# A change to a kernel

A Trainium2 kernel in Tile for eight cores. Each change is traced through the code before it is run; then its result is given, and at the end why.

## The inputs

From the reference program:

~~~python
kernel_name = 'mk_flamingo_gated_d1_seqx_r8_c3ecbb'
~~~

The reference program's inputs, by name, type and shape, before any split over the cores:

~~~text
x: bfloat16 [16, 256, 128]
ctx_512: bfloat16 [16, 64, 64]
g_xattn: bfloat16 [1]
g_ffn: bfloat16 [1]
L0_xattn_Wk: bfloat16 [128, 128]
L0_xattn_bk: bfloat16 [128]
L0_xattn_Wq: bfloat16 [128, 128]
L0_xattn_bq: bfloat16 [128]
L0_xattn_Wv: bfloat16 [128, 128]
L0_xattn_bv: bfloat16 [128]
L0_xattn_Wck: bfloat16 [64, 128]
L0_xattn_bck: bfloat16 [128]
L0_xattn_Wcq: bfloat16 [128, 128]
L0_xattn_bcq: bfloat16 [128]
L0_xattn_Wcv: bfloat16 [64, 128]
L0_xattn_bcv: bfloat16 [128]
L0_xattn_Wp: bfloat16 [128, 128]
L0_xattn_bp: bfloat16 [128]
L0_ffn_gate_w: bfloat16 [16, 128]
L0_ffn_w1: bfloat16 [16, 64, 128]
L0_ffn_w3: bfloat16 [16, 64, 128]
L0_ffn_w2: bfloat16 [16, 128, 64]
L0_ffn_sw1: bfloat16 [64, 128]
L0_ffn_sw3: bfloat16 [64, 128]
L0_ffn_sw2: bfloat16 [128, 64]
~~~

## The kernel

This version passes the check below.

~~~python
from contextlib import ExitStack
from concourse import mybir
from concourse.libnrt import CoreAddress
from concourse.replica_groups import get_dma_mask_from_physical, logical_to_physical_core_id
BF = mybir.dt.bfloat16
F32 = mybir.dt.float32
AF = mybir.ActivationFunctionType
OP = mybir.AluOpType
AX = mybir.AxisListType
ET = mybir.EngineType
SCALE = float(1.0 / 8.0 ** 0.5)
UNITS = [(0, 0), (0, 1), (1, 1), (1, 0)]
def input_shard_spec():
    eight = ("core_a", "core_b", "hbm")
    return {"x": (eight, None, None), "ctx_512": (eight, None, None)}
def kernel(tc, ins, outs):
    nc = tc.nc
    out = outs[0]
    X = {k.replace("L0_xattn_", "").replace("L0_ffn_", ""): v for k, v in ins.items()}
    with ExitStack() as es:
        cst = es.enter_context(tc.sbuf_pool(name="cst", bufs=1))
        wrk = es.enter_context(tc.sbuf_pool(name="wrk", bufs=2))
        pS = es.enter_context(tc.psum_pool(name="pS", bufs=2))
        pB = es.enter_context(tc.psum_pool(name="pB", bufs=1))
        def ct(shape, dt, name):
            return cst.tile(shape, dt, name=name, tag=name)
        def spair(dt=F32, n=512):
            return pS.tile([128, 2, n], dt, name="S", tag="S")
        def bank(dt=F32, n=512):
            return pB.tile([128, n], dt, name="bk", tag="bk", bufs=2)
        xp = ct([128, 2, 2, 128], BF, "xp")
        xv = X["x"][:, :, :].rearrange("b (w p) c -> p b w c", w=2)
        W = {n: ct([64 if n in ("Wck", "Wcv") else 128, 128], BF, "t" + n)
             for n in ("Wq", "Wk", "Wv", "Wcq", "Wck", "Wcv", "Wp")}
        ctxn = ct([128, 64], BF, "ctxn")
        bcol = ct([128, 4], BF, "bcol")
        gcol = ct([128, 2], BF, "gcol")
        bprow = ct([1, 128], BF, "bprow")
        gn = ct([16, 128], BF, "gn")
        w1n = ct([128, 9, 128], BF, "w1n")
        w3n = ct([128, 9, 128], BF, "w3n")
        w2n = ct([128, 17, 64], BF, "w2n")
        def ldw(q, n):
            q.dma_start(out=W[n][:], in_=X[n][:, :])
        nc.sync.dma_start(out=xp[:, 0], in_=xv[:, 0])
        ldw(nc.scalar, "Wk")
        nc.sync.dma_start(out=ctxn[:], in_=X["ctx_512"][:, :, :].flatten_outer_dims())
        ldw(nc.scalar, "Wq")
        nc.scalar.preload_act_table_set("natural_log_exp_and_others")
        ldw(nc.sync, "Wck")
        ldw(nc.sync, "Wcq")
        nc.sync.dma_start(out=xp[:, 1], in_=xv[:, 1])
        ldw(nc.sync, "Wv")
        ldw(nc.sync, "Wcv")
        nc.sync.dma_start(out=w3n[:, 0:8, :], in_=X["w3"][:, :, :].rearrange("e (q g) d -> (e q) g d", g=8))
        ldw(nc.sync, "Wp")
        nc.sync.dma_start(out=bprow[:], in_=X["bp"][:].unsqueeze(0))
        nc.sync.dma_start(out=w3n[0:64, 8, :], in_=X["sw3"][:, :])
        nc.sync.dma_start(out=gn[:], in_=X["gate_w"][:, :])
        nc.sync.dma_start(out=w1n[:, 0:8, :], in_=X["w1"][:, :, :].rearrange("e (q g) d -> (e q) g d", g=8))
        nc.sync.dma_start(out=w1n[0:64, 8, :], in_=X["sw1"][:, :])
        nc.sync.dma_start(out=w2n[:, 0:16, :], in_=X["w2"][:, :, :].rearrange("e d h -> d e h"))
        nc.sync.dma_start(out=w2n[:, 16, :], in_=X["sw2"][:, :])
        ident = ct([128, 128], BF, "ident")
        epst = ct([128, 2], F32, "epst")
        QM = ct([128, 2, 4, 256], BF, "QM")
        QC = ct([128, 2, 4, 256], BF, "QC")
        VB = ct([128, 2, 4, 8, 18], BF, "VB")
        VC = ct([128, 2, 8, 18], BF, "VC")
        tri = ct([128, 64], BF, "tri")
        ones1 = ct([1, 128], BF, "ones1")
        NP = 4
        P = [ct([128, 2, 512], BF, f"P{k}") for k in range(NP)]
        PC = [ct([128, 2, 512], BF, f"PC{k}") for k in range(2)]
        hm = ct([128, 4], F32, "hm")
        w2T = ct([128, 9, 128], BF, "w2T")
        nc.gpsimd.memset(ident[:], 1.0)
        nc.gpsimd.affine_select(out=ident[:], in_=ident[:], pattern=[[1, 128]], compare_op=OP.is_equal,
                                fill=0.0, base=0, channel_multiplier=-1)
        nc.vector.memset(epst[:, 0:1], 1e-5)
        nc.vector.memset(epst[:, 1:2], -0.5)
        nc.vector.memset(QM[:, 0], 0.0)
        nc.vector.memset(QC[:, 0], 0.0)
        nc.vector.reduce_sum(
            out=hm[:], in_=ident[:].rearrange("p (i j d) -> p j i d", j=4, d=8), axis=AX.XY)
        for i, n in ((0, "bq"), (1, "bcq")):
            nc.gpsimd.dma_start(out=bcol[:, i:i + 1], in_=X[n][:].unsqueeze(1))
        nc.gpsimd.memset(tri[:], 1.0)
        for h in range(2):
            nc.gpsimd.affine_select(out=tri[64 * h:64 * h + 64, :], in_=tri[64 * h:64 * h + 64, :], pattern=[[1, 64]],
                                    compare_op=OP.is_ge, fill=0.0, base=0, channel_multiplier=-1)
        nc.gpsimd.memset(VB[:, 0], 0.0)
        nc.gpsimd.memset(VC[:], 0.0)
        for h in range(2):
            sl = slice(64 * h, 64 * h + 64)
            nc.gpsimd.memset(VB[sl, 0, :, :, 9 * h + 8:9 * h + 9], 1.0)
            nc.gpsimd.memset(VC[sl, :, :, 9 * h + 8:9 * h + 9], 1.0)
        for k in range(NP):
            nc.gpsimd.memset(P[k][:, :, 0:64], 0.0)
        def late_consts():
            nc.gpsimd.memset(QM[:, 1], 0.0)
            nc.gpsimd.memset(QC[:, 1], 0.0)
            nc.gpsimd.memset(VB[:, 1], 0.0)
            for h in range(2):
                sl = slice(64 * h, 64 * h + 64)
                nc.gpsimd.memset(VB[sl, 1, :, :, 9 * h + 8:9 * h + 9], 1.0)
            for i, n in ((2, "bv"), (3, "bcv")):
                nc.gpsimd.dma_start(out=bcol[:, i:i + 1], in_=X[n][:].unsqueeze(1))
            nc.gpsimd.dma_start(out=gcol[:, 0:1], in_=X["g_xattn"][:].unsqueeze(0).broadcast_to([128, 1]))
            nc.gpsimd.dma_start(out=gcol[:, 1:2], in_=X["g_ffn"][:].unsqueeze(0).broadcast_to([128, 1]))
            nc.gpsimd.memset(ones1[:], 1.0)
            nc.gpsimd.memset(w1n[64:128, 8, :], 0.0)
            nc.gpsimd.memset(w3n[64:128, 8, :], 0.0)
            nc.gpsimd.memset(w2T[64:128, 8, :], 0.0)
        def stats(mv, w, src, tag):
            st = wrk.tile([128, 6], F32, name="st" + tag, tag="st")
            nc.vector.bn_stats(out=st[:], in_=src)
            nc.vector.bn_aggr(out=mv[:, w, :], in_=st[:])
        def rstd_pool(rs, var):
            nc.gpsimd.tensor_scalar(out=rs, in0=var, scalar1=epst[:, 0:1], scalar2=None, op0=OP.add)
            nc.gpsimd.tensor_tensor(out=rs, in0=rs, in1=epst[:, 1:2].broadcast_to(list(rs.shape)), op=OP.pow)
        def norm(dst, src, mean, rs):
            nc.vector.tensor_scalar(out=dst, in0=src, scalar1=mean, scalar2=rs, op0=OP.subtract, op1=OP.mult)
        xn = ct([128, 2, 2, 128], BF, "xn")
        xnT = ct([128, 2, 256], BF, "xnT")
        ctxT = ct([64, 128], BF, "ctxT")
        kT = ct([128, 2, 256], BF, "kT")
        qT = ct([128, 2, 2, 256], BF, "qT")
        kcT = ct([128, 128], BF, "kcT")
        KP = [ct([128, 2, 4, 2, 64], BF, f"KP{s}") for s in range(2)]
        KC = [ct([128, 2, 2, 64], BF, f"KC{s}") for s in range(2)]
        bcf = ct([128, 4], F32, "bcf")
        mvA = ct([128, 2, 2, 2], F32, "mvA")
        rsA = ct([128, 2, 2], F32, "rsA")
        def ln1_stats(b):
            for w in range(2):
                stats(mvA[:, b], w, xp[:, b, w, :], "a")
        def ln1_norm(b):
            for w in range(2):
                norm(xn[:, b, w, :], xp[:, b, w, :], mvA[:, b, w, 0:1], rsA[:, b, w:w + 1])
        def ln1_T(b):
            t = bank(BF, 1024)
            for w in range(2):
                nc.tensor.transpose(t[:, w * 128:w * 128 + 128], xn[:, b, w, :], ident[:])
            nc.vector.tensor_copy(xnT[:, b, :], t[:, 0:256])
        def kmask(b, s, eng):
            for h in range(2):
                eng.tensor_scalar(out=KP[s][:, b, :, h, :], in0=kT[:, b, :].rearrange("c (m k) -> c m k", k=64),
                                  scalar1=hm[:, 2 * s + h:2 * s + h + 1], scalar2=None, op0=OP.mult)
        def vproj(b):
            t = bank()
            for a in range(2):
                nc.tensor.matmul(t[:, a * 128:a * 128 + 128], lhsT=xnT[:, b, a * 128:a * 128 + 128], rhs=W["Wv"][:],
                                 start=True, stop=True)
            for h in range(2):
                for o in range(2):
                    src = t[64 * o:64 * o + 64, 0:256].rearrange("k (a p e d) -> k a p e d", a=2, e=2, d=8)[:, :, :, h, :]
                    dst = VB[64 * h:64 * h + 64, b].rearrange("k (a o) p e -> k a o p e", o=2)[:, :, o, :, 9 * h:9 * h + 8]
                    nc.vector.tensor_copy(dst, src)
        def vcproj():
            t = bank()
            nc.tensor.matmul(t[:, 0:128], lhsT=ctxT[:], rhs=W["Wcv"][:], start=True, stop=True)
            for h in range(2):
                for b in range(2):
                    src = t[64 * b:64 * b + 64, 0:128].rearrange("k (p e d) -> k p e d", e=2, d=8)[:, :, h, :]
                    nc.vector.tensor_copy(VC[64 * h:64 * h + 64, b, :, 9 * h:9 * h + 8], src)
        def qsplit(dst, src, b, engs):
            for i in range(4):
                rs = slice(32 * i, 32 * i + 32)
                engs[i].tensor_copy(dst[rs, b, i, :], src[rs, :])
        nctr = [0]
        class Item:
            pass
        def mk_item(u, kind, prs):
            it = Item()
            it.u, it.kind, it.prs = u, kind, prs
            return it
        def scores(it):
            b, qt = UNITS[it.u]
            q0 = 128 * qt
            S = it.S = spair()
            if it.kind == "C":
                it.P = PC[b]
                for pr in range(8):
                    i, s = pr // 2, pr % 2
                    nc.tensor.matmul(S[:, pr // 4, (pr % 4) * 128:(pr % 4) * 128 + 128],
                                     lhsT=KC[s][:, b].rearrange("c h k -> c (h k)"),
                                     rhs=QC[:, b, i, q0:q0 + 128], start=True, stop=True)
                nc.scalar.activation(out=it.P[:], in_=S[:], func=AF.Exp, scale=SCALE)
                return
            it.P = P[nctr[0] % NP]
            nctr[0] += 1
            if it.kind == "B":
                blocks = [(0, 64, 1, 64), (64, 128, 0, 0)]
                n = 320
            else:
                blocks = [(0, 64, 3, 192), (64, 128, 2, 128), (192, 128, 1, 128), (320, 128, 0, 128)]
                n = 448
            for x, pr in enumerate(it.prs):
                i, s = pr // 2, pr % 2
                for (c0, w, m, qa) in blocks:
                    nc.tensor.matmul(S[:, x, c0:c0 + w], lhsT=KP[s][:, b, m].rearrange("c h k -> c (h k)"),
                                     rhs=QM[:, b, i, qa:qa + w], start=True, stop=True)
                if it.kind == "B":
                    nc.tensor.matmul(S[:, x, 192:320], lhsT=KC[s][:, b].rearrange("c h k -> c (h k)"),
                                     rhs=QC[:, b, i, q0:q0 + 128], start=True, stop=True)
            nc.scalar.activation(out=it.P[:, :, 64:64 + n], in_=S[:, :, 0:n], func=AF.Exp, scale=SCALE)
        def mask(it, eng):
            if it.kind == "C":
                return
            mv_ = it.P[:, :, 64:192].rearrange("p i (a q) -> p i a q", q=64)
            eng.tensor_tensor(out=mv_, in0=mv_, in1=tri[:].unsqueeze(1).unsqueeze(1).broadcast_to([128, 2, 2, 64]),
                              op=OP.mult)
        Yt = {}
        def pv(it):
            b, qt = UNITS[it.u]
            if it.u not in Yt:
                Yt[it.u] = pB.tile([128, 2, 8, 18], F32, name="Y", tag="Y", bufs=1)
            Y = Yt[it.u]
            Pk = it.P
            if it.kind == "C":
                for pr in range(8):
                    nc.tensor.matmul(Y[:, 1, pr, :], lhsT=Pk[:, pr // 4, (pr % 4) * 128:(pr % 4) * 128 + 128],
                                     rhs=VC[:, b, pr, :], start=True, stop=True)
                return
            ms = [1, 0] if it.kind == "B" else [3, 2, 1, 0]
            for x, pr in enumerate(it.prs):
                for j, m in enumerate(ms):
                    nc.tensor.matmul(Y[:, 0, pr, :], lhsT=Pk[:, x, 128 * j:128 * j + 128], rhs=VB[:, b, m, pr, :],
                                     start=j == 0, stop=j == len(ms) - 1)
                if it.kind == "B":
                    nc.tensor.matmul(Y[:, 1, pr, :], lhsT=Pk[:, x, 256:384], rhs=VC[:, b, pr, :], start=True, stop=True)
        tg = ct([128, 2], F32, "tg")
        Wps = ct([128, 128], BF, "Wps")
        brow = ct([1, 128], BF, "brow")
        bvc = ct([128, 1], BF, "bvc")
        w1T = ct([128, 9, 128], BF, "w1T")
        w3T = ct([128, 9, 128], BF, "w3T")
        gT = ct([128, 16], BF, "gT")
        def gates():
            nc.scalar.activation(out=tg[:], in_=gcol[:], func=AF.Exp, scale=2.0)
            nc.vector.tensor_scalar(out=tg[:], in0=tg[:], scalar1=1.0, scalar2=None, op0=OP.add)
            nc.vector.reciprocal(tg[:], tg[:])
            nc.vector.tensor_scalar(out=tg[:], in0=tg[:], scalar1=-2.0, scalar2=1.0, op0=OP.mult, op1=OP.add)
            nc.vector.tensor_scalar(out=Wps[:], in0=W["Wp"][:], scalar1=tg[:, 0:1], scalar2=None, op0=OP.mult)
            nc.vector.tensor_tensor(out=bvc[:], in0=bcol[:, 2:3], in1=bcol[:, 3:4], op=OP.add)
        def bias_row():
            t = bank()
            nc.tensor.matmul(t[0:1, 0:128], lhsT=bvc[:], rhs=Wps[:], start=True, stop=True)
            nc.vector.scalar_tensor_tensor(out=brow[:], in0=bprow[:], scalar=tg[0:1, 0:1], in1=t[0:1, 0:128],
                                           op0=OP.mult, op1=OP.add)
        def wT(src, dst, g0, n):
            t = bank(BF, 1024)
            for g in range(n):
                nc.tensor.transpose(t[:, g * 128:g * 128 + 128], src[:, g0 + g, :], ident[:])
            nc.vector.tensor_copy(dst[:, g0:g0 + n, :].rearrange("p g c -> p (g c)"), t[:, 0:n * 128])
        def gTprep():
            t = bank(BF, 1024)
            nc.tensor.transpose(t[:, 0:16], gn[:], ident[0:16, 0:16])
            nc.vector.tensor_copy(gT[:], t[:, 0:16])
        def w2prep(part):
            t = bank(BF, 1024)
            if part < 2:
                w2v = w2n[:, 0:16, :].rearrange("d e (q g) -> d g e q", g=8)
                for g in range(4):
                    nc.tensor.transpose(t[:, g * 128:g * 128 + 128], w2v[:, 4 * part + g, :, :], ident[:])
                nc.vector.tensor_scalar(out=w2T[:, 4 * part:4 * part + 4, :].rearrange("p g c -> p (g c)"),
                                        in0=t[:, 0:512], scalar1=tg[:, 1:2], scalar2=None, op0=OP.mult)
            else:
                nc.tensor.transpose(t[0:64, 0:128], w2n[:, 16, :], ident[:])
                nc.vector.tensor_scalar(out=w2T[0:64, 8, :], in0=t[0:64, 0:128], scalar1=tg[0:64, 1:2], scalar2=None,
                                        op0=OP.mult)
        x1 = pB.tile([128, 4, 128], F32, name="x1", tag="x1", bufs=1)
        res = ct([128, 4, 128], BF, "res")
        def chain(u, last):
            b, qt = UNITS[u]
            Y = Yt[u]
            rc = wrk.tile([128, 2, 16], F32, name="rc", tag="rc")
            yn = wrk.tile([128, 2, 128], BF, name="yn", tag="yn")
            yv = Y[:].rearrange("p s a (e d) -> p s (a e) d", d=9)
            nc.vector.reciprocal(rc[:], yv[:, :, :, 8])
            nc.vector.tensor_tensor(out=yn[:].rearrange("p s (h d) -> p s h d", d=8), in0=yv[:, :, :, 0:8],
                                    in1=rc[:].unsqueeze(3).broadcast_to([128, 2, 16, 8]), op=OP.mult)
            xo = x1[:, u, :]
            nc.tensor.matmul(xo, lhsT=ident[:], rhs=xp[:, b, qt, :], start=u == 0, stop=False, skip_group_check=True)
            nc.tensor.matmul(xo, lhsT=ones1[:], rhs=brow[:], start=False, stop=False, skip_group_check=True)
            yield
            t = bank()
            for s in range(2):
                nc.tensor.matmul(t[:, 0:128], lhsT=yn[:, s, :], rhs=ident[:], start=s == 0, stop=s == 1)
            yT = wrk.tile([128, 128], BF, name="yT", tag="yT")
            nc.vector.tensor_copy(yT[:], t[:, 0:128])
            yield
            nc.tensor.matmul(xo, lhsT=yT[:], rhs=Wps[:], start=False, stop=False, skip_group_check=True)
            mv = wrk.tile([128, 1, 2], F32, name="mv", tag="mv")
            rs = wrk.tile([128, 1], F32, name="rs", tag="rs")
            stats(mv, 0, xo, "b")
            rstd_pool(rs[:], mv[:, 0, 1:2])
            x2 = wrk.tile([128, 128], BF, name="x2", tag="x2")
            norm(x2[:], xo, mv[:, 0, 0:1], rs[:])
            yield
            t = bank(BF, 1024)
            nc.tensor.transpose(t[:, 0:128], x2[:], ident[:])
            x2T = ct([128, 128], BF, f"x2T{u}")
            nc.vector.tensor_copy(x2T[:], t[:, 0:128])
            yield
            lg = bank()
            nc.tensor.matmul(lg[:, 0:16], lhsT=x2T[:], rhs=gT[:], start=True, stop=True)
            m8 = wrk.tile([128, 8], F32, name="m8", tag="m8")
            sh = wrk.tile([128, 16], F32, name="sh", tag="sh")
            ex = wrk.tile([128, 16], F32, name="ex", tag="ex")
            th = wrk.tile([128, 16], F32, name="th", tag="th")
            sm = wrk.tile([128, 1], F32, name="sm", tag="sm")
            nc.vector.max(out=m8[:], in_=lg[:, 0:16])
            nc.vector.tensor_scalar(out=sh[:], in0=lg[:, 0:16], scalar1=m8[:, 0:1], scalar2=None, op0=OP.subtract)
            if not last:
                nc.scalar.activation(out=ex[:], in_=sh[:], func=AF.Exp)
            else:
                den = wrk.tile([128, 16], F32, name="den", tag="den")
                nc.scalar.activation(out=ex[:], in_=sh[:], func=AF.Tanh, scale=0.5)
                nc.vector.tensor_scalar(out=den[:], in0=ex[:], scalar1=-1.0, scalar2=1.0, op0=OP.mult, op1=OP.add)
                nc.vector.reciprocal(den[:], den[:])
                nc.vector.scalar_tensor_tensor(out=ex[:], in0=ex[:], scalar=1.0, in1=den[:], op0=OP.add, op1=OP.mult)
            yield
            nc.vector.scalar_tensor_tensor(out=th[:], in0=lg[:, 0:16], scalar=m8[:, 3:4], in1=ex[:], op0=OP.is_ge,
                                           op1=OP.mult, accum_out=sm[:])
            nc.vector.reciprocal(sm[:], sm[:])
            cmb = wrk.tile([128, 16, 8], BF, name="cmb", tag="cmb")
            nc.vector.tensor_scalar(out=cmb[:], in0=th[:].unsqueeze(2).broadcast_to([128, 16, 8]), scalar1=sm[:],
                                    scalar2=None, op0=OP.mult)
            yield
            t = bank()
            nc.tensor.matmul(t[:, 0:128], lhsT=cmb[:].rearrange("p e r -> p (e r)"), rhs=ident[:], start=True, stop=True)
            cB = ct([128, 128], BF, f"cB{u}")
            nc.vector.tensor_copy(cB[:], t[:, 0:128])
            yield
            h3 = [bank(), bank()]
            uu = ct([128, 9, 128], BF, f"uu{u}")
            for k in range(2):
                for g in range(4):
                    nc.tensor.matmul(h3[k][:, g * 128:g * 128 + 128], lhsT=w3T[:, 4 * k + g, :], rhs=x2T[:],
                                     start=True, stop=True)
                nc.vector.tensor_tensor(out=uu[:, 4 * k:4 * k + 4, :], in0=h3[k][:].rearrange("p (g t) -> p g t", g=4),
                                        in1=cB[:].unsqueeze(1).broadcast_to([128, 4, 128]), op=OP.mult)
                if not last:
                    yield
            t = bank()
            nc.tensor.matmul(t[:, 0:128], lhsT=w3T[:, 8, :], rhs=x2T[:], start=True, stop=True)
            nc.vector.tensor_copy(uu[:, 8, :], t[:, 0:128])
            done[u] = (x2T, uu)
            yield
        done = {}
        sil = {}
        def moe_h1(u):
            x2T, uu = done[u]
            S = spair()
            for g in range(8):
                nc.tensor.matmul(S[:, g // 4, (g % 4) * 128:(g % 4) * 128 + 128], lhsT=w1T[:, g, :], rhs=x2T[:],
                                 start=True, stop=True)
            t = bank()
            nc.tensor.matmul(t[:, 0:128], lhsT=w1T[:, 8, :], rhs=x2T[:], start=True, stop=True)
            sl = wrk.tile([128, 9, 128], BF, name="sil", tag="sil")
            nc.scalar.activation(out=sl[:, 0:8, :].rearrange("p (b g) c -> p b (g c)", b=2), in_=S[:], func=AF.Silu)
            nc.scalar.activation(out=sl[:, 8, :], in_=t[:, 0:128], func=AF.Silu)
            sil[u] = sl
        def moe_out(u, eng):
            x2T, uu = done[u]
            act = wrk.tile([128, 9, 128], BF, name="act", tag="act")
            for g0, n in ((0, 4), (4, 5)):
                eng.tensor_tensor(out=act[:, g0:g0 + n, :], in0=uu[:, g0:g0 + n, :], in1=sil[u][:, g0:g0 + n, :],
                                  op=OP.mult)
                for g in range(g0, g0 + n):
                    nc.tensor.matmul(x1[:, u, :], lhsT=act[:, g, :], rhs=w2T[:, g, :], start=False, stop=g == 8,
                                     skip_group_check=True)
            nc.vector.tensor_copy(res[:, u, :], x1[:, u, :])
        ev0 = ct([128, 8, 3, 128], BF, "ev0")
        ev1 = ct([128, 8, 128], BF, "ev1")
        t = bank(BF, 1024)
        nc.tensor.transpose(t[0:64, 0:128], ctxn[:], ident[:])
        ln1_stats(0)
        nc.scalar.activation(out=rsA[:, 0], in_=mvA[:, 0, :, 1], func=AF.Ln, bias=epst[:, 0:1])
        nc.scalar.activation(out=rsA[:, 0], in_=rsA[:, 0], func=AF.Exp, scale=-0.5)
        nc.vector.tensor_copy(ctxT[:], t[0:64, 0:128])
        ln1_norm(0)
        t = bank()
        nc.tensor.matmul(t[:, 0:128], lhsT=W["Wck"][:], rhs=ctxT[:], start=True, stop=True)
        nc.scalar.copy(kcT[:], t[:, 0:128])
        ln1_T(0)
        nc.vector.tensor_copy(bcf[:, 0:2], bcol[:, 0:2])
        for s in range(2):
            for h in range(2):
                nc.gpsimd.tensor_scalar(out=KC[s][:, :, h, :], in0=kcT[:].rearrange("c (b k) -> c b k", k=64),
                                        scalar1=hm[:, 2 * s + h:2 * s + h + 1], scalar2=None, op0=OP.mult)
        t = spair()
        tq = spair()
        nc.tensor.matmul(t[:, 0, 0:256], lhsT=W["Wk"][:], rhs=xnT[:, 0, :], start=True, stop=True)
        nc.tensor.matmul(tq[:, 0, 0:256], lhsT=W["Wq"][:], rhs=xnT[:, 0, :], start=True, stop=True)
        nc.tensor.matmul(tq[:, 1, 0:256], lhsT=W["Wcq"][:], rhs=xnT[:, 0, :], start=True, stop=True)
        nc.vector.tensor_copy(kT[:, 0, :], t[:, 0, 0:256])
        def qev(j, i, eng):
            r = slice(32 * i, 32 * i + 32)
            dst = (QM, QC)[j]
            if eng is nc.scalar:
                nc.scalar.activation(out=dst[r, 0, i, :], in_=tq[r, j, 0:256], func=AF.Identity, bias=bcf[r, j:j + 1])
            else:
                eng.tensor_scalar(out=dst[r, 0, i, :], in0=tq[r, j, 0:256], scalar1=bcf[r, j:j + 1], scalar2=None,
                                  op0=OP.add)
        qev(0, 0, nc.scalar)
        qev(1, 0, nc.scalar)
        kmask(0, 0, nc.vector)
        kmask(0, 1, nc.vector)
        qev(0, 1, nc.scalar)
        qev(1, 1, nc.vector)
        qev(0, 2, nc.vector)
        qev(1, 2, nc.vector)
        qev(0, 3, nc.vector)
        qev(1, 3, nc.vector)
        def proj1():
            t = bank()
            nc.tensor.matmul(t[:, 0:256], lhsT=W["Wk"][:], rhs=xnT[:, 1, :], start=True, stop=True)
            nc.vector.tensor_copy(kT[:, 1, :], t[:, 0:256])
            kmask(1, 0, nc.vector)
            kmask(1, 1, nc.vector)
        def proj1q():
            t = bank()
            for j, n in enumerate(("Wq", "Wcq")):
                nc.tensor.matmul(t[:, j * 256:j * 256 + 256], lhsT=W[n][:], rhs=xnT[:, 1, :], start=True, stop=True)
                nc.vector.tensor_scalar(out=qT[:, 1, j, :], in0=t[:, j * 256:j * 256 + 256], scalar1=bcf[:, j:j + 1],
                                        scalar2=None, op0=OP.add)
            for j, dst in enumerate((QC, QM)):
                qsplit(dst, qT[:, 1, 1 - j, :], 1, [nc.vector] * 4)
        items = []
        for u, (b, qt) in enumerate(UNITS):
            if qt == 0:
                items += [mk_item(u, "B", (2 * k, 2 * k + 1)) for k in range(4)]
            else:
                items += [mk_item(u, "C", ())] + [mk_item(u, "A", (2 * k, 2 * k + 1)) for k in range(4)]
        fill = {
            0: [lambda: vproj(0), vcproj, lambda: ln1_stats(1), lambda: rstd_pool(rsA[:, 1], mvA[:, 1, :, 1]), late_consts],
            1: [lambda: ln1_norm(1)],
            2: [lambda: ln1_T(1)],
            3: [proj1, lambda: vproj(1)],
            4: [gates, proj1q],
            5: [bias_row, lambda: wT(w3n, w3T, 0, 4)],
            6: [gTprep, lambda: wT(w3n, w3T, 4, 5)],
        }
        chains = []
        chain_at = {6: 0, 11: 1, 16: 2}
        later = [lambda: wT(w1n, w1T, 0, 4), lambda: wT(w1n, w1T, 4, 5), lambda: w2prep(0), lambda: w2prep(1),
                 lambda: w2prep(2)]
        with tc.collective(replica_groups=[list(range(8))], shared_outs=[ev0[:], ev1[:]], sems=2) as cc:
            for k, it in enumerate(items):
                scores(it)
                mask(it, nc.gpsimd)
                for f in fill.get(k, []):
                    f()
                for c in chains:
                    next(c, None)
                if k >= 9 and later:
                    later.pop(0)()
                if k >= 2:
                    pv(items[k - 2])
                if k - 2 in (3, 8, 13):
                    c = chain({3: 0, 8: 1, 13: 2}[k - 2], False)
                    next(c)
                    chains.append(c)
            pv(items[-2])
            pv(items[-1])
            for c in chains:
                for _ in c:
                    pass
            for f in later:
                f()
            c3 = chain(3, True)
            next(c3)
            moe_h1(0)
            next(c3)
            next(c3)
            moe_h1(1)
            next(c3)
            moe_out(0, nc.gpsimd)
            next(c3)
            moe_h1(2)
            next(c3)
            moe_out(1, nc.gpsimd)
            next(c3)
            moe_out(2, nc.gpsimd)
            for _ in c3:
                pass
            moe_h1(3)
            ov = out[:, :, :].rearrange("(r b) (w p) c -> p b w r c", b=2, w=2)
            def send(idx):
                src = (res[:, 0:3, :], res[:, 3, :])[idx]
                dst = (ev0, ev1)[idx]
                for arm in tc.SwitchCoreId([ET.Pool, ET.SP]):
                    r = arm.logical % 8
                    base = arm.logical - r
                    ph = [logical_to_physical_core_id(base + k, arm.node_id_4) for k in range(8)]
                    if r != 0:
                        tgt = CoreAddress.from_physical(ph[0])
                        cc.remote_dma(dst[:, r], src, remote_sem=cc.sems[idx],
                                      pid=tgt.pnc, routing_id=tgt.rid,
                                      dma_engine_mask=get_dma_mask_from_physical(ph[r], ph[0]))
                    else:
                        for x, u in enumerate(((0, 1, 2), (3,))[idx]):
                            b, qt = UNITS[u]
                            nc.sync.dma_start(out=ov[:, b, qt, 0], in_=res[:, u, :])
                        if idx == 0:
                            cc.wait_entry_barrier(synchronizes=[ev0[:], ev1[:]])
                        tot = sum(bin(get_dma_mask_from_physical(ph[k], ph[0])).count("1") for k in range(1, 8))
                        cc.wait_inc(cc.sems[idx], tot, acquire=[dst[:]])
                        for x, u in enumerate(((0, 1, 2), (3,))[idx]):
                            b, qt = UNITS[u]
                            src1 = ev0[:, 1:8, x, :] if idx == 0 else ev1[:, 1:8, :]
                            nc.sync.dma_start(out=ov[:, b, qt, 1:8], in_=src1)
            send(0)
            moe_out(3, nc.vector)
            send(1)
~~~

## The check

Each version is built for the chip and then run in the instruction-level simulator with its race detector on. The run must end, and the outputs must be finite and agree with the reference within bounds. A version can fail by a data race, a semaphore race, a deadlock, NaN or inf, wrong values, a read of memory that it has not written, or a refusal by the build. The simulator fills memory that was never written with NaN and refuses most reads of bytes that still belong to an earlier tile. Tile gives a tile its slot at its first write; tiles of one tag take their slots in the order in which the code first writes them, while other ready work may be reordered; a deadlock over slots is found when the kernel is built.

## Change 1, to the kernel above

~~~diff
--- before.py
+++ after.py
@@ -18,6 +18,7 @@
     out = outs[0]
     X = {k.replace("L0_xattn_", "").replace("L0_ffn_", ""): v for k, v in ins.items()}
     with ExitStack() as es:
+        es.enter_context(tc.manual_schedule())
         cst = es.enter_context(tc.sbuf_pool(name="cst", bufs=1))
         wrk = es.enter_context(tc.sbuf_pool(name="wrk", bufs=2))
         pS = es.enter_context(tc.psum_pool(name="pS", bufs=2))
@@ -35,6 +36,7 @@
         ctxn = ct([128, 64], BF, "ctxn")
         bcol = ct([128, 4], BF, "bcol")
         gcol = ct([128, 2], BF, "gcol")
+        brow2 = ct([1, 2, 128], BF, "brow2")
         bprow = ct([1, 128], BF, "bprow")
         gn = ct([16, 128], BF, "gn")
         w1n = ct([128, 9, 128], BF, "w1n")
@@ -45,16 +47,22 @@
         nc.sync.dma_start(out=xp[:, 0], in_=xv[:, 0])
         ldw(nc.scalar, "Wk")
         nc.sync.dma_start(out=ctxn[:], in_=X["ctx_512"][:, :, :].flatten_outer_dims())
-        ldw(nc.scalar, "Wq")
         nc.scalar.preload_act_table_set("natural_log_exp_and_others")
         ldw(nc.sync, "Wck")
+        ldw(nc.sync, "Wq")
+        nc.sync.dma_start(out=brow2[:, 0, :], in_=X["bq"][:].unsqueeze(0))
         ldw(nc.sync, "Wcq")
+        nc.sync.dma_start(out=brow2[:, 1, :], in_=X["bcq"][:].unsqueeze(0))
         nc.sync.dma_start(out=xp[:, 1], in_=xv[:, 1])
         ldw(nc.sync, "Wv")
         ldw(nc.sync, "Wcv")
+        ldw(nc.sync, "Wp")
+        nc.sync.dma_start(out=gcol[:, 0:1], in_=X["g_xattn"][:].unsqueeze(0).broadcast_to([128, 1]))
+        nc.sync.dma_start(out=gcol[:, 1:2], in_=X["g_ffn"][:].unsqueeze(0).broadcast_to([128, 1]))
+        for i, n in ((2, "bv"), (3, "bcv")):
+            nc.sync.dma_start(out=bcol[:, i:i + 1], in_=X[n][:].unsqueeze(1))
+        nc.sync.dma_start(out=bprow[:], in_=X["bp"][:].unsqueeze(0))
         nc.sync.dma_start(out=w3n[:, 0:8, :], in_=X["w3"][:, :, :].rearrange("e (q g) d -> (e q) g d", g=8))
-        ldw(nc.sync, "Wp")
-        nc.sync.dma_start(out=bprow[:], in_=X["bp"][:].unsqueeze(0))
         nc.sync.dma_start(out=w3n[0:64, 8, :], in_=X["sw3"][:, :])
         nc.sync.dma_start(out=gn[:], in_=X["gate_w"][:, :])
         nc.sync.dma_start(out=w1n[:, 0:8, :], in_=X["w1"][:, :, :].rearrange("e (q g) d -> (e q) g d", g=8))
@@ -63,12 +71,11 @@
         nc.sync.dma_start(out=w2n[:, 16, :], in_=X["sw2"][:, :])
         ident = ct([128, 128], BF, "ident")
         epst = ct([128, 2], F32, "epst")
-        QM = ct([128, 2, 4, 256], BF, "QM")
-        QC = ct([128, 2, 4, 256], BF, "QC")
+        QQ = ct([128, 2, 4, 2, 256], BF, "QQ")
         VB = ct([128, 2, 4, 8, 18], BF, "VB")
         VC = ct([128, 2, 8, 18], BF, "VC")
         tri = ct([128, 64], BF, "tri")
-        ones1 = ct([1, 128], BF, "ones1")
+        ones1 = ct([1, 256], BF, "ones1")
         NP = 4
         P = [ct([128, 2, 512], BF, f"P{k}") for k in range(NP)]
         PC = [ct([128, 2, 512], BF, f"PC{k}") for k in range(2)]
@@ -79,45 +86,30 @@
                                 fill=0.0, base=0, channel_multiplier=-1)
         nc.vector.memset(epst[:, 0:1], 1e-5)
         nc.vector.memset(epst[:, 1:2], -0.5)
-        nc.vector.memset(QM[:, 0], 0.0)
-        nc.vector.memset(QC[:, 0], 0.0)
-        nc.vector.reduce_sum(
-            out=hm[:], in_=ident[:].rearrange("p (i j d) -> p j i d", j=4, d=8), axis=AX.XY)
-        for i, n in ((0, "bq"), (1, "bcq")):
-            nc.gpsimd.dma_start(out=bcol[:, i:i + 1], in_=X[n][:].unsqueeze(1))
+        nc.vector.memset(ones1[:], 1.0)
+        nc.vector.memset(QQ[:, 0], 0.0)
+        nc.vector.memset(QQ[:, 1], 0.0)
+        nc.gpsimd.memset(VB[:], 0.0)
+        nc.gpsimd.memset(VC[:], 0.0)
+        for h in range(2):
+            sl = slice(64 * h, 64 * h + 64)
+            nc.gpsimd.memset(VB[sl, :, :, :, 9 * h + 8:9 * h + 9], 1.0)
+            nc.gpsimd.memset(VC[sl, :, :, 9 * h + 8:9 * h + 9], 1.0)
         nc.gpsimd.memset(tri[:], 1.0)
         for h in range(2):
             nc.gpsimd.affine_select(out=tri[64 * h:64 * h + 64, :], in_=tri[64 * h:64 * h + 64, :], pattern=[[1, 64]],
                                     compare_op=OP.is_ge, fill=0.0, base=0, channel_multiplier=-1)
-        nc.gpsimd.memset(VB[:, 0], 0.0)
-        nc.gpsimd.memset(VC[:], 0.0)
-        for h in range(2):
-            sl = slice(64 * h, 64 * h + 64)
-            nc.gpsimd.memset(VB[sl, 0, :, :, 9 * h + 8:9 * h + 9], 1.0)
-            nc.gpsimd.memset(VC[sl, :, :, 9 * h + 8:9 * h + 9], 1.0)
         for k in range(NP):
             nc.gpsimd.memset(P[k][:, :, 0:64], 0.0)
-        def late_consts():
-            nc.gpsimd.memset(QM[:, 1], 0.0)
-            nc.gpsimd.memset(QC[:, 1], 0.0)
-            nc.gpsimd.memset(VB[:, 1], 0.0)
-            for h in range(2):
-                sl = slice(64 * h, 64 * h + 64)
-                nc.gpsimd.memset(VB[sl, 1, :, :, 9 * h + 8:9 * h + 9], 1.0)
-            for i, n in ((2, "bv"), (3, "bcv")):
-                nc.gpsimd.dma_start(out=bcol[:, i:i + 1], in_=X[n][:].unsqueeze(1))
-            nc.gpsimd.dma_start(out=gcol[:, 0:1], in_=X["g_xattn"][:].unsqueeze(0).broadcast_to([128, 1]))
-            nc.gpsimd.dma_start(out=gcol[:, 1:2], in_=X["g_ffn"][:].unsqueeze(0).broadcast_to([128, 1]))
-            nc.gpsimd.memset(ones1[:], 1.0)
-            nc.gpsimd.memset(w1n[64:128, 8, :], 0.0)
-            nc.gpsimd.memset(w3n[64:128, 8, :], 0.0)
-            nc.gpsimd.memset(w2T[64:128, 8, :], 0.0)
+        nc.gpsimd.memset(w1n[64:128, 8, :], 0.0)
+        nc.gpsimd.memset(w3n[64:128, 8, :], 0.0)
+        nc.gpsimd.memset(w2T[64:128, 8, :], 0.0)
         def stats(mv, w, src, tag):
             st = wrk.tile([128, 6], F32, name="st" + tag, tag="st")
             nc.vector.bn_stats(out=st[:], in_=src)
             nc.vector.bn_aggr(out=mv[:, w, :], in_=st[:])
         def rstd_pool(rs, var):
-            nc.gpsimd.tensor_scalar(out=rs, in0=var, scalar1=epst[:, 0:1], scalar2=None, op0=OP.add)
+            nc.vector.tensor_scalar(out=rs, in0=var, scalar1=1e-5, scalar2=None, op0=OP.add)
             nc.gpsimd.tensor_tensor(out=rs, in0=rs, in1=epst[:, 1:2].broadcast_to(list(rs.shape)), op=OP.pow)
         def norm(dst, src, mean, rs):
             nc.vector.tensor_scalar(out=dst, in0=src, scalar1=mean, scalar2=rs, op0=OP.subtract, op1=OP.mult)
@@ -125,11 +117,9 @@
         xnT = ct([128, 2, 256], BF, "xnT")
         ctxT = ct([64, 128], BF, "ctxT")
         kT = ct([128, 2, 256], BF, "kT")
-        qT = ct([128, 2, 2, 256], BF, "qT")
-        kcT = ct([128, 128], BF, "kcT")
+        qT = ct([128, 512], BF, "qT")
         KP = [ct([128, 2, 4, 2, 64], BF, f"KP{s}") for s in range(2)]
         KC = [ct([128, 2, 2, 64], BF, f"KC{s}") for s in range(2)]
-        bcf = ct([128, 4], F32, "bcf")
         mvA = ct([128, 2, 2, 2], F32, "mvA")
         rsA = ct([128, 2, 2], F32, "rsA")
         def ln1_stats(b):
@@ -164,10 +154,16 @@
                 for b in range(2):
                     src = t[64 * b:64 * b + 64, 0:128].rearrange("k (p e d) -> k p e d", e=2, d=8)[:, :, h, :]
                     nc.vector.tensor_copy(VC[64 * h:64 * h + 64, b, :, 9 * h:9 * h + 8], src)
-        def qsplit(dst, src, b, engs):
-            for i in range(4):
-                rs = slice(32 * i, 32 * i + 32)
-                engs[i].tensor_copy(dst[rs, b, i, :], src[rs, :])
+        def qproj(b):
+            t = bank()
+            for j, n in enumerate(("Wq", "Wcq")):
+                o = t[:, 256 * j:256 * j + 256]
+                nc.tensor.matmul(o, lhsT=W[n][:], rhs=xnT[:, b, :], start=True, stop=False)
+                nc.tensor.matmul(o, lhsT=brow2[:, j, :], rhs=ones1[:], start=False, stop=True)
+            return t
+        def qgroup(b, i):
+            r = slice(32 * i, 32 * i + 32)
+            return r, QQ[r, b, i].rearrange("p j q -> p (j q)")
         nctr = [0]
         class Item:
             pass
@@ -185,7 +181,7 @@
                     i, s = pr // 2, pr % 2
                     nc.tensor.matmul(S[:, pr // 4, (pr % 4) * 128:(pr % 4) * 128 + 128],
                                      lhsT=KC[s][:, b].rearrange("c h k -> c (h k)"),
-                                     rhs=QC[:, b, i, q0:q0 + 128], start=True, stop=True)
+                                     rhs=QQ[:, b, i, 1, q0:q0 + 128], start=True, stop=True)
                 nc.scalar.activation(out=it.P[:], in_=S[:], func=AF.Exp, scale=SCALE)
                 return
             it.P = P[nctr[0] % NP]
@@ -200,10 +196,10 @@
                 i, s = pr // 2, pr % 2
                 for (c0, w, m, qa) in blocks:
                     nc.tensor.matmul(S[:, x, c0:c0 + w], lhsT=KP[s][:, b, m].rearrange("c h k -> c (h k)"),
-                                     rhs=QM[:, b, i, qa:qa + w], start=True, stop=True)
+                                     rhs=QQ[:, b, i, 0, qa:qa + w], start=True, stop=True)
                 if it.kind == "B":
                     nc.tensor.matmul(S[:, x, 192:320], lhsT=KC[s][:, b].rearrange("c h k -> c (h k)"),
-                                     rhs=QC[:, b, i, q0:q0 + 128], start=True, stop=True)
+                                     rhs=QQ[:, b, i, 1, q0:q0 + 128], start=True, stop=True)
             nc.scalar.activation(out=it.P[:, :, 64:64 + n], in_=S[:, :, 0:n], func=AF.Exp, scale=SCALE)
         def mask(it, eng):
             if it.kind == "C":
@@ -283,7 +279,7 @@
                                     in1=rc[:].unsqueeze(3).broadcast_to([128, 2, 16, 8]), op=OP.mult)
             xo = x1[:, u, :]
             nc.tensor.matmul(xo, lhsT=ident[:], rhs=xp[:, b, qt, :], start=u == 0, stop=False, skip_group_check=True)
-            nc.tensor.matmul(xo, lhsT=ones1[:], rhs=brow[:], start=False, stop=False, skip_group_check=True)
+            nc.tensor.matmul(xo, lhsT=ones1[:, 0:128], rhs=brow[:], start=False, stop=False, skip_group_check=True)
             yield
             t = bank()
             for s in range(2):
@@ -313,7 +309,7 @@
             sm = wrk.tile([128, 1], F32, name="sm", tag="sm")
             nc.vector.max(out=m8[:], in_=lg[:, 0:16])
             nc.vector.tensor_scalar(out=sh[:], in0=lg[:, 0:16], scalar1=m8[:, 0:1], scalar2=None, op0=OP.subtract)
-            if not last:
+            if u < 2:
                 nc.scalar.activation(out=ex[:], in_=sh[:], func=AF.Exp)
             else:
                 den = wrk.tile([128, 16], F32, name="den", tag="den")
@@ -375,118 +371,114 @@
             nc.vector.tensor_copy(res[:, u, :], x1[:, u, :])
         ev0 = ct([128, 8, 3, 128], BF, "ev0")
         ev1 = ct([128, 8, 128], BF, "ev1")
+        items = []
+        for u, (b, qt) in enumerate(UNITS):
+            if qt == 0:
+                items += [mk_item(u, "B", (2 * k, 2 * k + 1)) for k in range(4)]
+            else:
+                items += [mk_item(u, "C", ())] + [mk_item(u, "A", (2 * k, 2 * k + 1)) for k in range(4)]
         t = bank(BF, 1024)
         nc.tensor.transpose(t[0:64, 0:128], ctxn[:], ident[:])
         ln1_stats(0)
         nc.scalar.activation(out=rsA[:, 0], in_=mvA[:, 0, :, 1], func=AF.Ln, bias=epst[:, 0:1])
         nc.scalar.activation(out=rsA[:, 0], in_=rsA[:, 0], func=AF.Exp, scale=-0.5)
         nc.vector.tensor_copy(ctxT[:], t[0:64, 0:128])
+        nc.vector.reduce_sum(
+            out=hm[:], in_=ident[:].rearrange("p (i j d) -> p j i d", j=4, d=8), axis=AX.XY)
         ln1_norm(0)
-        t = bank()
-        nc.tensor.matmul(t[:, 0:128], lhsT=W["Wck"][:], rhs=ctxT[:], start=True, stop=True)
-        nc.scalar.copy(kcT[:], t[:, 0:128])
-        ln1_T(0)
-        nc.vector.tensor_copy(bcf[:, 0:2], bcol[:, 0:2])
+        tkc = bank()
+        nc.tensor.matmul(tkc[:, 0:128], lhsT=W["Wck"][:], rhs=ctxT[:], start=True, stop=True)
         for s in range(2):
             for h in range(2):
-                nc.gpsimd.tensor_scalar(out=KC[s][:, :, h, :], in0=kcT[:].rearrange("c (b k) -> c b k", k=64),
-                                        scalar1=hm[:, 2 * s + h:2 * s + h + 1], scalar2=None, op0=OP.mult)
-        t = spair()
-        tq = spair()
-        nc.tensor.matmul(t[:, 0, 0:256], lhsT=W["Wk"][:], rhs=xnT[:, 0, :], start=True, stop=True)
-        nc.tensor.matmul(tq[:, 0, 0:256], lhsT=W["Wq"][:], rhs=xnT[:, 0, :], start=True, stop=True)
-        nc.tensor.matmul(tq[:, 1, 0:256], lhsT=W["Wcq"][:], rhs=xnT[:, 0, :], start=True, stop=True)
-        nc.vector.tensor_copy(kT[:, 0, :], t[:, 0, 0:256])
-        def qev(j, i, eng):
-            r = slice(32 * i, 32 * i + 32)
-            dst = (QM, QC)[j]
-            if eng is nc.scalar:
-                nc.scalar.activation(out=dst[r, 0, i, :], in_=tq[r, j, 0:256], func=AF.Identity, bias=bcf[r, j:j + 1])
-            else:
-                eng.tensor_scalar(out=dst[r, 0, i, :], in0=tq[r, j, 0:256], scalar1=bcf[r, j:j + 1], scalar2=None,
-                                  op0=OP.add)
-        qev(0, 0, nc.scalar)
-        qev(1, 0, nc.scalar)
+                nc.scalar.activation(out=KC[s][:, :, h, :], in_=tkc[:, 0:128].rearrange("c (b k) -> c b k", k=64),
+                                     func=AF.Copy, scale=hm[:, 2 * s + h:2 * s + h + 1])
+        ln1_T(0)
+        t = bank()
+        nc.tensor.matmul(t[:, 0:256], lhsT=W["Wk"][:], rhs=xnT[:, 0, :], start=True, stop=True)
+        tq = qproj(0)
+        nc.vector.tensor_copy(kT[:, 0, :], t[:, 0:256])
+        for i in range(2):
+            r, dst = qgroup(0, i)
+            nc.scalar.copy(dst, tq[r, :])
         kmask(0, 0, nc.vector)
         kmask(0, 1, nc.vector)
-        qev(0, 1, nc.scalar)
-        qev(1, 1, nc.vector)
-        qev(0, 2, nc.vector)
-        qev(1, 2, nc.vector)
-        qev(0, 3, nc.vector)
-        qev(1, 3, nc.vector)
-        def proj1():
+        for i in range(2, 4):
+            r, dst = qgroup(0, i)
+            nc.vector.tensor_copy(dst, tq[r, :])
+        def kproj1():
             t = bank()
             nc.tensor.matmul(t[:, 0:256], lhsT=W["Wk"][:], rhs=xnT[:, 1, :], start=True, stop=True)
             nc.vector.tensor_copy(kT[:, 1, :], t[:, 0:256])
             kmask(1, 0, nc.vector)
             kmask(1, 1, nc.vector)
-        def proj1q():
-            t = bank()
-            for j, n in enumerate(("Wq", "Wcq")):
-                nc.tensor.matmul(t[:, j * 256:j * 256 + 256], lhsT=W[n][:], rhs=xnT[:, 1, :], start=True, stop=True)
-                nc.vector.tensor_scalar(out=qT[:, 1, j, :], in0=t[:, j * 256:j * 256 + 256], scalar1=bcf[:, j:j + 1],
-                                        scalar2=None, op0=OP.add)
-            for j, dst in enumerate((QC, QM)):
-                qsplit(dst, qT[:, 1, 1 - j, :], 1, [nc.vector] * 4)
-        items = []
-        for u, (b, qt) in enumerate(UNITS):
-            if qt == 0:
-                items += [mk_item(u, "B", (2 * k, 2 * k + 1)) for k in range(4)]
-            else:
-                items += [mk_item(u, "C", ())] + [mk_item(u, "A", (2 * k, 2 * k + 1)) for k in range(4)]
+        def qproj1():
+            t = qproj(1)
+            nc.vector.tensor_copy(qT[:], t[:])
+            for i in range(4):
+                r, dst = qgroup(1, i)
+                nc.vector.tensor_copy(dst, qT[r, :])
         fill = {
-            0: [lambda: vproj(0), vcproj, lambda: ln1_stats(1), lambda: rstd_pool(rsA[:, 1], mvA[:, 1, :, 1]), late_consts],
-            1: [lambda: ln1_norm(1)],
-            2: [lambda: ln1_T(1)],
-            3: [proj1, lambda: vproj(1)],
-            4: [gates, proj1q],
-            5: [bias_row, lambda: wT(w3n, w3T, 0, 4)],
-            6: [gTprep, lambda: wT(w3n, w3T, 4, 5)],
+            1: [lambda: vproj(0), vcproj],
+            2: [lambda: ln1_stats(1), lambda: rstd_pool(rsA[:, 1], mvA[:, 1, :, 1])],
+            4: [lambda: ln1_norm(1), gates],
+            5: [lambda: ln1_T(1), bias_row],
+            6: [kproj1, lambda: vproj(1)],
+            7: [qproj1],
+            8: [gTprep, lambda: wT(w3n, w3T, 0, 4)],
+            9: [lambda: wT(w3n, w3T, 4, 5)],
+            10: [lambda: wT(w1n, w1T, 0, 4)],
+            11: [lambda: wT(w1n, w1T, 4, 5)],
+            12: [lambda: w2prep(0)],
+            13: [lambda: w2prep(1)],
+            14: [lambda: w2prep(2)],
         }
         chains = []
-        chain_at = {6: 0, 11: 1, 16: 2}
-        later = [lambda: wT(w1n, w1T, 0, 4), lambda: wT(w1n, w1T, 4, 5), lambda: w2prep(0), lambda: w2prep(1),
-                 lambda: w2prep(2)]
+        tail_start = len(items)
         with tc.collective(replica_groups=[list(range(8))], shared_outs=[ev0[:], ev1[:]], sems=2) as cc:
             for k, it in enumerate(items):
                 scores(it)
                 mask(it, nc.gpsimd)
+                if k >= 2:
+                    pv(items[k - 2])
+                for c in chains:
+                    next(c, None)
                 for f in fill.get(k, []):
                     f()
-                for c in chains:
-                    next(c, None)
-                if k >= 9 and later:
-                    later.pop(0)()
-                if k >= 2:
-                    pv(items[k - 2])
                 if k - 2 in (3, 8, 13):
                     c = chain({3: 0, 8: 1, 13: 2}[k - 2], False)
                     next(c)
                     chains.append(c)
             pv(items[-2])
             pv(items[-1])
-            for c in chains:
-                for _ in c:
-                    pass
-            for f in later:
-                f()
             c3 = chain(3, True)
             next(c3)
+            c1, c2 = chains[1], chains[2]
             moe_h1(0)
             next(c3)
+            next(c1, None)
+            next(c2, None)
+            next(c3)
+            next(c1, None)
+            next(c2, None)
+            moe_out(0, nc.gpsimd)
+            next(c3)
+            next(c1, None)
+            next(c2, None)
+            next(c1, None)
+            next(c2, None)
             next(c3)
             moe_h1(1)
-            next(c3)
-            moe_out(0, nc.gpsimd)
+            next(c2, None)
+            next(c3)
+            moe_out(1, nc.gpsimd)
+            next(c2, None)
+            for _ in c2:
+                pass
             next(c3)
             moe_h1(2)
-            next(c3)
-            moe_out(1, nc.gpsimd)
-            next(c3)
-            moe_out(2, nc.gpsimd)
             for _ in c3:
                 pass
+            moe_out(2, nc.gpsimd)
             moe_h1(3)
             ov = out[:, :, :].rearrange("(r b) (w p) c -> p b w r c", b=2, w=2)
             def send(idx):
~~~

### Trace

1. Hunks, in order.
   - `tc.manual_schedule()` is entered before the pools.
   - `brow2` [1,2,128] is new. Loads of Wq, bq, bcq, Wp, the gates, bv, bcv and bp move to the sync queue.
   - `QM`/`QC` merge into `QQ` [128,2,4,2,256]. `ones1` widens to [1,256]. `late_consts` is dissolved into the prologue.
   - `rstd_pool` does its add on VectorE with an immediate. `qT` shrinks; `kcT` and `bcf` go.
   - `qproj`/`qgroup` replace `qev`, `qsplit` and `proj1q`. The scores read `QQ`.
   - The exponential switches to tanh for `u >= 2`. KC is written by ScalarE from PSUM.
   - The fill table, chain order and tail interleave change. Tags touched: `bk` (2 slots), `S`, `Y`, and the `wrk` tags.

2. Does every reader of a renamed or removed buffer still have a writer? `bcol[:, 0:2]` loses its writers. Its readers were `bcf`, which is gone; `gates` reads only columns 2:3 and 3:4, which the sync loop `((2, "bv"), (3, "bcv"))` fills. `gcol`, `bprow` and `Wp` are all loaded before the first `gates`. `ones1` is set by `nc.vector.memset(ones1[:], 1.0)`, and the chain reads its first 128 columns. `w1n`, `w3n` and `w2T` rows 64:128 of block 8 are still zeroed, on partitions disjoint from the DMAs. Nothing is left unwritten.

3. Query projection. `t` is [128,512] fp32, exactly one bank. For j=0 the output is columns 0:256: Wq with `start=True`, then `brow2[:, 0, :]` [1,128] against `ones1` [1,256], giving [128,256] with `start=False`. For j=1 the start clears the bits of the whole bank. The Trainium skill's PSUM page says such a start clears bits, not data, so a group that is already finished keeps its sums. The j=0 group is closed by then, TensorE keeps issue order, and no j=0 accumulation follows. The bias adds bq[c] on every query column, as the former per-partition bias did.

4. Layout of the copy. `QQ[r, b, i]` is [32,2,256], flattened to [32,512] with j outer, matching `t[:, 256*j:...]`. Groups i=0..3 start at partitions 0, 32, 64 and 96. Index 0 is read where QM was and index 1 where QC was. Other partitions of each `QQ[:, b, i]` stay zero from the two vector memsets, which precede the copies. ScalarE reads quadrants 0 and 1 of the `tq` bank and VectorE quadrants 2 and 3; same-bank pairs of engines are serialized within a tile in any case.

5. KC: `func=AF.Copy, scale=hm[...]` takes a [128,1] fp32 pointer scale, which ACTIVATE accepts; PSUM input and bf16 SBUF output are legal. `hm` is written by `reduce_sum`, traced before these activations. VectorE's immediate add on `rs` is legal; Pool's pow touches SBUF only. The wider `VB` memset has strides 18 over 2·4·8 elements, which fits the pattern limit.

6. Fill timing by item. Items 0–3 are unit 0, 4–8 unit 1, 9–13 unit 2, 14–17 unit 3.
   - pv(0) runs at k=2; `vproj(0)` and `vcproj` ran at k=1.
   - Item 9 reads `QQ[:, 1]`; `qproj1` ran at k=7. Item 10 reads KP for b=1 and VB[:,1] is read at k=12; both were made at k=6. `ln1_norm(1)` at k=4 follows the statistics at k=2, and `ln1_T(1)` follows at k=5.
   - Chain 0 starts at the end of k=5, after `bias_row` in the same trip, so `brow` exists.
   - Chain 0 reaches logits at k=9; `gTprep` ran at k=8. It reaches `w3T` at k=12; the transposes ran at k=8 and k=9.
   - `w1T` comes at k=10 and 11 and `w2T` at k=12 to 14, all before the tail.

7. Is Y, with one slot, released in written order? Chain 0 reads all of Y in its first segment at the end of k=5; pv(4) opens the next Y at k=6. Chain 1: k=10 against pv(9) at k=11. Chain 2: k=15 against pv(14) at k=16. Chain 3 starts after pv(17). Each release is written before the next first write.

8. With a fixed order, a slot wait on a later instruction of the same engine, or on one that itself waits behind the waiting write, would deadlock the build. Which `bk` tile stays open across a yield? Only `lg`, from segment 5 to segment 6; `h3[1]` takes its slot at its first write, in segment 9.
   - Prologue: `tkc`, `ln1_T`, Wk's and `tq` each have at most two live, each drained before the reuse.
   - Chain 0: `lg` at k=9, then `wT(w3n, w3T, 4, 5)`, then segment 6 at k=10. One bank lies between.
   - Chain 1: `lg` at k=14, then `w2prep(2)`, then segment 6 at k=15. One bank.
   - Chain 2 in the tail: `lg`, then chain 3's x2 transpose, then segment 6. One bank.
   - Chain 3: `lg`, then `moe_h1(1)`'s bank, then chain 2's segment 8 opens `h3[0]`, then segment 6. Two banks.

9. Does that last case close a cycle? `h3[0]` is second after `lg`. By strict rotation it would need `lg`'s slot: TensorE would wait for VectorE's `th`, which lies behind the `uu` product that waits for TensorE. But slots come from a free pool. `moe_h1(1)`'s tile has its last access, the Silu of `t[:, 0:128]`, already written; its slot is the free one, and `lg` keeps the other. No cycle then, but this is the narrowest place.

10. Chain progress in the tail. After k=17 chain 1 has done segment 8 and chain 2 segment 3. Chain 0 set `done[0]` at k=14, so `moe_h1(0)` finds it. Chain 1 does segments 9 and 10 in the next two calls, setting `done[1]` before `moe_h1(1)`. Chain 2 does 4, 5, 6, 7, 8, 9, and `for _ in c2` finishes it before `moe_h1(2)`. Chain 3 is exhausted before `moe_h1(3)`. `res[:, 0:3]` is complete before `send(0)`.

11. `wrk` tags with two slots: `yn`, `x2`, `ex`, `m8` and `cmb` of chain 1 are all consumed before chain 3 writes their second successor. `sil` alternates production and use. The `S` pair is read by the Exp or Silu written right after it.

12. Values: (1+tanh(x/2))/(1−tanh(x/2)) equals exp(x); with x ≤ 0 the denominator lies in [1,2]. For `u = 2` this agrees with the former Exp. x1's only `start=True` is still chain 0's first matmul, at k=5, ahead of every other x1 write.

13. Every printed dependency points backward in written order, so the fixed order has no cycle apart from the slot question of step 9. How `manual_schedule` treats slots and the core switch is not printed. The riskiest new access is `h3[0]` of chain 2 while chain 3's `lg` is open, closed by the Silu that frees `moe_h1(1)`'s bank. The forecast is a pass, with a slot deadlock as the main alternative.

Verdict before the run: it passes the check (chance of passing: 70 in 100).

### Result

The version passed the check.

## Why change 1 passed

A near version read memory that it had not written, or went out of bounds:

~~~text
concourse.bass_interp.WorkerFailure: Worker process crashed during simulation: 1 (exit code 1), 2 (exit code 1), 3 (exit code 1), 4 (exit code 1), 5 (exit code 1), 6 (exit code 1), 7 (exit code 1), 8 (exit code 1)
Worker 1 raised RuntimeError: Attempt to read data for sbuf tensor brow_201 (id: 51) accessed memory that's uninitialized
(The other workers' errors are in this exception's `raised`, and on stderr.)
~~~

From that version to this one:

~~~diff
--- before.py
+++ after.py
@@ -421,8 +421,8 @@
             1: [lambda: vproj(0), vcproj],
             2: [lambda: ln1_stats(1), lambda: rstd_pool(rsA[:, 1], mvA[:, 1, :, 1])],
-            4: [lambda: ln1_norm(1)],
-            5: [lambda: ln1_T(1), gates],
+            4: [lambda: ln1_norm(1), gates],
+            5: [lambda: ln1_T(1), bias_row],
             6: [kproj1, lambda: vproj(1)],
-            7: [bias_row, qproj1],
+            7: [qproj1],
             8: [gTprep, lambda: wT(w3n, w3T, 0, 4)],
             9: [lambda: wT(w3n, w3T, 4, 5)],
~~~

The passing version holds because `brow` is written before its first reader: both fall in the same trip, k=5, in the right order. In the loop the `fill` entries run first, and only then does `if k - 2 in (3, 8, 13)` start chain 0. Its first segment issues `nc.tensor.matmul(xo, lhsT=ones1[:, 0:128], rhs=brow[:], ...)`. The entry `5: [lambda: ln1_T(1), bias_row]` writes `brow` just ahead of it, and `4: [lambda: ln1_norm(1), gates]` has already made `Wps`, `bvc` and `tg`, which `bias_row` reads.

In the near version `gates` stood at 5 and `bias_row` at 7. Chain 0 still started at the end of k=5, so its matmul was written two trips before the only writer of `brow`. The message names that tensor: `brow_201` "accessed memory that's uninitialized". The lines that differ move exactly these two calls.

The deciding rule comes from the code and the message: in straight code, Tile by itself forms a dependency of a read on a write only where the code has already written that write. In such code Tile adds no wait of its own for a later writer, whatever the engines do. Without that wait a chip would add stale SBUF bytes to unit 0's residual (not run).

The trace in hindsight. The forecast was right. Step 6 decided it: chain 0 starts at the end of k=5 "after `bias_row` in the same trip, so `brow` exists", which is the line on which the near version broke. Recounted, the logits of chain 0 at k=9, its `done[0]` at k=14, the Y releases at k=5, 10 and 15, and the banks between `lg` and segment 6 (one, one, one, two) all stand. One detail of step 1 is false: the loads of `Wp` and of `bp` into `bprow` were on `nc.sync` already and only moved earlier in that queue. Nothing later rests on it.

Step 9 rested on slots coming from a free pool and step 13 on an unprinted `manual_schedule`. The pass settles that no slot cycle arose in this build. It settles nothing about chip timing.

To carry over. When a fill table is re-timed beside generators that start at fixed trips, find the first segment that reads each prepared buffer and check that its writer is called earlier, down to the order of calls within one trip.
